# A change to a kernel

A Trainium2 kernel in raw Bass. Each change is traced through the code before it is run; then its result is given, and at the end why.

## The inputs

The reference program's inputs, by name, type and shape:

~~~text
x: float32 [64, 128, 128]
adj: float32 [64, 128, 128]
nodemask: float32 [64, 128]
L0_gnn_W: float32 [128, 128]
L0_gnn_a: float32 [4, 64]
L1_gnn_eps: float32 [1]
L1_gnn_W1: float32 [128, 256]
L1_gnn_b1: float32 [256]
L1_gnn_W2: float32 [256, 128]
L1_gnn_b2: float32 [128]
L2_gnn_weight: float32 [128, 128]
L2_gnn_bias: float32 [128]
L3_gnn_weight: float32 [5, 128, 128]
L3_gnn_w_ih: float32 [384, 128]
L3_gnn_w_hh: float32 [384, 128]
L3_gnn_b_ih: float32 [384]
L3_gnn_b_hh: float32 [384]
~~~

## The kernel

This version passes the check below. Parts that the changes do not touch are left out, as marked.

~~~python
from contextlib import ExitStack
import concourse.bass as bass
from concourse import mybir
from concourse.alu_op_type import AluOpType as ALU
ACT = mybir.ActivationFunctionType
AXIS = mybir.AxisListType
F32 = mybir.dt.float32
F16 = mybir.dt.float16
BF16 = mybir.dt.bfloat16
I32 = mybir.dt.int32
GRAPHS, NODES, DIM = 64, 128, 128
HEADS = 4
HEAD_DIM = DIM // HEADS
HIDDEN = 256
GRU_STEPS = 5
GATES = 3
GROUP = 4
GROUPS = GRAPHS // GROUP
COLS = GROUP * NODES
STREAMS = 2
PAIRS = GROUPS // STREAMS
BANKS = 4
SLOTS = STREAMS * GRU_STEPS
LOOP_FROM = 2
EPS = 1e-5
SLOPE = 0.2
MASKED = -(2.0 ** 120)
LO_ROW = 32
SCALE_EXP = 12
SCORE_EXP = 7
LEAST = 2.0 ** -60
def mm(nc, out, lhsT, rhs, start=True, stop=True):
    return nc.tensor.matmul(out, lhsT, rhs, start=start, stop=stop)
def build(nc, io):
    with ExitStack() as ctx:
        def sb(name, shape, dt=F32):
            return ctx.enter_context(nc.sbuf_tensor(name, shape, dt))
        t = {}
        t["x"] = sb("x_all", [128, GRAPHS, DIM])
        t["edges"] = sb("edges", [128, GRAPHS, NODES], F16)
        t["h0T"] = sb("h0T", [128, GRAPHS, NODES])
        t["ident"] = sb("ident", [128, 128])
        t["ident16"] = sb("ident16", [128, 128], F16)
# ... lines 44 to 55 left out
        t["gru_w"] = sb("gru_w", [128, 2, GRU_STEPS + 1, GATES * DIM], F16)
        t["gates_b"] = sb("gates_b", [128, 9])
        t["mask"] = sb("mask", [128, GRAPHS])
        psum = ctx.enter_context(nc.psum_tensor("psum", [128, STREAMS, BANKS, 512], F32))
        prologue(nc, io, t, psum)
        first_layers(nc, io, t, psum)
        gru_layer(nc, io, t, psum)
B_R, B_Z, B_NZ, B_IN, B_HN, UNSCALE, N_UNSCALE, SCALE, E_UNSCALE = range(9)
def prologue(nc, io, t, psum):
    with ExitStack() as ctx:
        def sb(name, shape, dt=F32):
            return ctx.enter_context(nc.sbuf_tensor(name, shape, dt))
        def sem(name):
            return ctx.enter_context(nc.semaphore(name))
# ... lines 70 to 89 left out
        turned = sem("weights_transposed")
# ... lines 91 to 96 left out
        P = psum[:, :, :, :].rearrange("p s b c -> p (s b) c")
# ... lines 98 to 119 left out
        @block.sync
        def _(sp):
            for out, in_ in loads:
                sp.dma_start(out, in_).then_inc(loaded, 16)
            with nc.allow_non_contiguous_dma(reason="bias vectors of 256 or 384 numbers, one per partition"):
                for out, in_ in columns:
                    sp.dma_start(out, in_).then_inc(loaded, 16)
        @block.gpsimd
        def _(pool):
            for k, eye in enumerate((t["ident"], t["ident16"], t["identb"])):
                pool.memset(eye[:, :], 0.0).then_inc(glink, 1)
                pool.wait_ge(glink, k + 1)
                pool.affine_select(out=eye[:, :], in_=eye[:, :], compare_op=ALU.not_equal, fill=1.0, base=0,
                                   pattern=[[-1, 128]], channel_multiplier=1).then_inc(made, 1)
            pool.memset(ones[:, :], 1.0).then_inc(made, 1)
            links = 3
            for pick, row in ((t["pick_i"], 0), (t["pick_j"], HEADS)):
                pool.memset(pick[:, :, :], 0.0).then_inc(glink, 1)
                links += 1
                for part in (0, LO_ROW):
                    pool.wait_ge(glink, links)
                    pool.affine_select(out=pick[:, :, :], in_=pick[:, :, :], compare_op=ALU.not_equal, fill=1.0,
                                       base=-(row + part), pattern=[[-1, HEADS], [0, 128]],
                                       channel_multiplier=1).then_inc(glink, 1)
                    links += 1
        @block.tensor
        def _(pe):
            pe.wait_ge(made, 4)
            pe.wait_ge(loaded, all_loaded)
            sources = [gw[:, l, :] for l in range(GRU_STEPS)] + [wi[:, k, :] for k in range(GATES)] + \
                      [wh[:, k, :] for k in range(GATES)]
            for k, src in enumerate(sources):
                nc.tensor.transpose(P[:, k // 4, k % 4 * 128:(k % 4 + 1) * 128], src, t["ident"][:, :])
            nc.tensor.transpose(P[:, 2, 384:384 + GRAPHS], nm[:, :], t["ident"][0:64, 0:64]).then_inc(turned, 1)
            pe.wait_ge(kept, 1)
            for l in range(GRU_STEPS):
                last = mm(nc, P[:, 3 + l, 0:GATES * DIM], gwT[:, l, :], wiT[:, :])
            last.then_inc(fused, 1)
            pe.wait_ge(maxed, 1)
            nc.tensor.transpose(P[0:1, 0, 0:128], top[:, 0:1], t["ident"][:, :])
            nc.tensor.transpose(P[0:1, 0, 128:256], top[:, 1:2], t["ident"][:, :]).then_inc(scale_step, 1)
            pe.wait_ge(maxed, 2)
            mm(nc, P[:, 1, 0:2], ones[:, :], top1[:, 0:2]).then_inc(scale_step, 1)
        @block.vector
        def _(dve):
# ... lines 165 to 182 left out
            linked(v.tensor_copy(gb[:, B_IN:B_IN + 1], bi[:, 2:3]))
            dve.wait_ge(turned, 1)
            v.tensor_copy(gwT[:, 0:4, :], P[:, 0, :].rearrange("p (l e) -> p l e", l=4))
            v.tensor_copy(gwT[:, 4, :], P[:, 1, 0:128])
# ... lines 187 to 193 left out
            v.tensor_reduce(top[:, 0:1], gf[:, :, :].rearrange("p l c -> p (l c)"), AXIS.X, ALU.max,
                            apply_absolute_value=True).then_inc(maxed, 1)
            dve.wait_ge(scale_step, 1)
            linked(v.tensor_reduce(top1[:, 2:4], P[0:1, 0, 0:256].rearrange("p (k c) -> p k c", k=2), AXIS.X, ALU.max))
            v.tensor_scalar(top1[:, 0:2], top1[:, 2:4], LEAST, None, ALU.max).then_inc(maxed, 1)
            dve.wait_ge(scale_step, 2)
            for k, (exp, scale, unscale) in enumerate(((SCALE_EXP, gb[:, SCALE:SCALE + 1], gb[:, UNSCALE:UNSCALE + 1]),
# ... lines 201 to 216 left out
def first_layers(nc, io, t, psum):
    with ExitStack() as ctx:
        def one(name, shape, dt=F32):
            return ctx.enter_context(nc.sbuf_tensor(name, shape, dt))
        def two(name, shape, dt=F32):
            return [one(f"{name}{s}", shape, dt) for s in range(2)]
        def sem(name):
            return ctx.enter_context(nc.semaphore(name))
        LAYERS = range(4)
# ... lines 226 to 249 left out
        passed = {e: sem(f"{e}_passed") for e in ("vector", "scalar", "gpsimd")}
# ... lines 251 to 282 left out
        z_psum = [sem(f"z_psum{n}") for n in range(2)]
        z_ready = [sem(f"z_ready{n}") for n in range(2)]
# ... lines 285 to 290 left out
        B_LATE, B_TURN, B_HW, B_WIDE = 4, 5, 6, 7
        P = psum[:, :, :, :].rearrange("p s b c -> p (s b) c")
        BACKS = 4
        class Group:
            def __init__(self, p, q, back):
                self.p, self.q, self.back = p, q, back
                self.number = p * 2 + (q - back)
# ... lines 298 to 310 left out
        def xs(group):
            return t["x"][:, group.all, :]
        def flat(x):
            return x.rearrange("p g n -> p (g n)")
        def slots(eng, slot):
            def one_slot(p, q):
                def at(back):
                    group = Group(p, q, back)
                    return group if group.exists else None
                slot(at)
            for p in range(LOOP_FROM):
                for q in range(2):
                    one_slot(p, q)
            with eng.Fori(LOOP_FROM, GROUPS // 2) as p:
                for q in range(2):
                    one_slot(p, q)
            for q in range(BACKS - 1):
                one_slot(GROUPS // 2, q)
# ... lines 329 to 340 left out
        def _(sp):
            def load(p, first):
                for q in range(2):
                    group = Group(p, q, 0)
                    if not first:
                        sp.wait_ge(x_loaded[q], 16 * p)
                    sp.dma_start(xs(group), io["x"][group.all].rearrange("g n d -> n g d")).then_inc(x_loaded[q], 16)
                    if not first:
                        sp.wait_ge(adjT_psum, group.before(2).count)
                        sp.wait_ge(gone_ready, group.before(2).count)
                        sp.wait_ge(edges_ready, group.before(2).count)
                    sp.dma_start(adj[q][:, :, :], io["adj"][group.all].rearrange("g n m -> n g m"))\
                        .then_inc(adj_loaded[q], 16)
            load(0, True)
            with sp.Fori(1, GROUPS // 2) as p:
                load(p, False)
# ... lines 357 to 379 left out
            def slot(at):
                if at(1):
                    add_self(at(1))
                if at(2):
                    bias(at(2), 1, t["b3"])
                if at(0):
                    less_max(at(0), 0)
                    less_max(at(0), 1)
                    less_max(at(0), 2)
                if at(1):
                    bias(at(1), 0, t["b2"])
                if at(0):
                    less_max(at(0), 3)
                    add_attended(at(0))
# ... lines 394 to 402 left out
                    last = nc.tensor.transpose(P[:, bank, g * 128:(g + 1) * 128], src[:, g, :], t["ident"][:, :])
# ... lines 404 to 438 left out
                    last = nc.tensor.transpose(P[:, g, h * 128:(h + 1) * 128], prob[:, g, h, :], t["ident"][:, :])
# ... lines 440 to 448 left out
            def neighbours(group, n, bank, near, signal):
                pe.wait_ge(y_ready[n + 1], group.count)
                pe.wait_ge(signal, group.count)
                if n == 1:
                    wait_users(pe, (h0T_kept, group.before(1)))
                for g in range(GROUP):
                    last = mm(nc, P[:, bank, g * 128:(g + 1) * 128], y[n + 1][:, g, :], near[:, g, :])
                last.then_inc(z_psum[n], 1)
# ... lines 457 to 481 left out
            def slot(at):
                if at(1):
                    turn_prob(at(1), 2)
                if at(2):
                    out_0(at(2))
                if at(0):
                    turn_y0(at(0))
                if at(1):
                    turn_prob(at(1), 3)
                    for g in range(GROUP):
                        attend(at(1), g)
                if at(0):
                    score_terms(at(0))
                if at(1):
                    turn_adj(at(1))
                if at(3):
                    turn_y3(at(3))
                if at(0):
                    scores(at(0), 0)
                    scores(at(0), 1)
                    scores(at(0), 2)
                if at(2):
                    neighbours(at(2), 1, B_LATE, adjT[at(2).odd], adjT_ready)
                if at(0):
                    scores(at(0), 3)
                    project(at(0))
                if at(2):
                    out_1(at(2))
                if at(1):
                    neighbours(at(1), 0, B_TURN, adjT1[at(1).odd], adjT1_ready)
                if at(0):
                    turn_prob(at(0), 0)
                if at(1):
                    hidden(at(1), 0, B_WIDE)
                    hidden(at(1), 1, B_TURN)
                if at(0):
                    turn_prob(at(0), 1)
            pe.wait_ge(constants, 3)
            slots(pe, slot)
        @block.scalar
        def _(act):
            a = nc.scalar
            wait_apart = apart(act, "scalar")
            def rstd_of(group, n):
                act.wait_ge(var_ready[n], group.count)
                a.activation(log_var[n][:, :], mean_var[n][:, :, 1], ACT.Ln, bias=eps_col[:, 0:1]).then_inc(log_done[n], 1)
                act.wait_ge(log_done[n], group.count)
                a.activation(rstd[n][:, :], log_var[n][:, :], ACT.Exp, scale=-0.5).then_inc(rstd_ready[n], 1)
            def normalise(group, n):
                wait_apart(shift_ready[n], group.count)
# ... lines 532 to 535 left out
            def keep_hT(group):
                act.wait_ge(yT_psum, group.count)
                if group.before(1).exists:
                    act.wait_ge(e_psum, group.before(1).count)
                    act.wait_ge(hW_psum, group.before(1).count)
                a.activation(hT[:, :], P[:, B_TURN, :], ACT.Relu).then_inc(hT_ready, 1)
            def keep_e(group):
                act.wait_ge(e_psum, group.count)
                if group.before(2).exists:
                    act.wait_ge(score_ready, group.before(2).graph_count(GROUP - 1))
                a.copy(e_parts[group.odd][:, :], P[:, B_WIDE, :]).then_inc(e_hi, 1)
            def keep_hW(group):
                act.wait_ge(hW_psum, group.count)
                if group.before(2).exists:
                    act.wait_ge(att_psum, group.before(2).count)
                a.copy(hW[group.odd][:, :, :, 0:HEAD_DIM],
                       P[:, B_HW, :].rearrange("p (g h d) -> p g h d", g=GROUP, h=HEADS)).then_inc(hW_ready, 1)
            def keep_adjT(group):
                act.wait_ge(adjT_psum, group.count)
                if group.before(2).exists:
                    act.wait_ge(z_psum[1], group.before(2).count)
                a.copy(flat(adjT[group.odd][:, :, :]), P[:, B_TURN, :]).then_inc(adjT_ready, 1)
            def slope(group, g):
                act.wait_ge(score_ready, group.graph_count(g))
                a.activation(prob[:, g, :, :].rearrange("p h m -> p (h m)"), P[:, g, :], ACT.Copy, scale=SLOPE)\
                    .then_inc(sloped, 1)
            def exponential(group, g):
                act.wait_ge(shifted, group.graph_count(g))
                a.activation(prob[:, g, :, :], prob[:, g, :, :], ACT.Exp, scale=t["gates_b"][:, E_UNSCALE:E_UNSCALE + 1])\
                    .then_inc(exp_done, 1)
            def keep_probT(group, g):
                act.wait_ge(probT_psum, group.graph_count(g))
                a.copy(probT[:, g, :, :].rearrange("p h n -> p (h n)"), P[:, g, :]).then_inc(probT_act, 1)
            def keep_z(group, n, bank):
                act.wait_ge(z_psum[n], group.count)
                a.copy(flat(zT[n][:, :, :]), P[:, bank, :]).then_inc(z_ready[n], 1)
            def keep_hidden(group, k, bank):
                act.wait_ge(hid_psum[k], group.count)
                a.activation(hid[:, k, :], P[:, bank, :], ACT.Relu, bias=t["b1"][:, k:k + 1]).then_inc(hid_ready[k], 1)
            def slot(at):
                if at(1):
                    exponential(at(1), 1)
                    exponential(at(1), 2)
                if at(2):
                    keep_hidden(at(2), 0, B_WIDE)
                    keep_hidden(at(2), 1, B_TURN)
                if at(0):
                    rstd_of(at(0), 0)
                if at(1):
                    keep_hW(at(1))
                if at(3):
                    rstd_of(at(3), 3)
                if at(1):
                    exponential(at(1), 3)
                    keep_probT(at(1), 0)
                    keep_probT(at(1), 2)
                if at(0):
                    keep_hT(at(0))
                if at(3):
                    normalise(at(3), 3)
                if at(2):
                    rstd_of(at(2), 2)
                if at(0):
                    keep_e(at(0))
                if at(1):
                    keep_adjT(at(1))
                if at(2):
                    normalise(at(2), 2)
                if at(0):
                    slope(at(0), 0)
                    slope(at(0), 1)
                if at(1):
                    rstd_of(at(1), 1)
                if at(0):
                    slope(at(0), 2)
                if at(2):
                    keep_z(at(2), 1, B_LATE)
                if at(1):
                    normalise(at(1), 1)
                if at(0):
                    slope(at(0), 3)
                    exponential(at(0), 0)
                if at(1):
                    keep_z(at(1), 0, B_TURN)
            act.preload_act_table_set("natural_log_exp_and_others")
            act.wait_ge(constants, 3)
            slots(act, slot)
        @block.vector
        def _(dve):
            v = nc.vector
            wait_apart = apart(dve, "vector")
            def moments(group, n, signal, count):
                wait_apart(signal, count)
# ... lines 629 to 655 left out
                v.tensor_scalar(t["edges"][:, group.all, :], adj[group.odd][:, :, :], 0.0, None, ALU.not_equal)\
                    .then_inc(edges_ready, 1)
            def keep_e_lo(group):
                dve.wait_ge(e_hi, group.count)
                v.tensor_tensor(e_parts[group.odd][LO_ROW:2 * LO_ROW, :], P[LO_ROW:2 * LO_ROW, B_WIDE, :],
                                e_parts[group.odd][LO_ROW:2 * LO_ROW, :], ALU.subtract).then_inc(e_lo, 1)
            def leaky(group, g):
                row = prob[:, g, :, :].rearrange("p h m -> p (h m)")
# ... lines 664 to 671 left out
            def divide(group):
# ... lines 673 to 676 left out
                v.tensor_tensor(att[:, :, :, :], sums[:, :, :, 0:HEAD_DIM],
                                rsum[:, :, :].unsqueeze(3).to_broadcast([128, GROUP, HEADS, HEAD_DIM]),
                                ALU.mult).then_inc(att_done, 1)
            def add_out(group, n, bank):
                dve.wait_ge(out_psum[n], group.count)
                dve.wait_ge(biased[n], group.count)
                v.tensor_tensor(xs(group), P[:, bank, :].rearrange("p (g d) -> p g d", g=GROUP), xs(group), ALU.add)\
                    .then_inc(x_added[n], 1)
            def keep_h0T(group):
                dve.wait_ge(h0T_psum, group.count)
                v.tensor_copy(t["h0T"][:, group.all, :], P[:, B_LATE, :].rearrange("p (g n) -> p g n", g=GROUP))\
                    .then_inc(h0T_kept, 1)
            def slot(at):
                if at(1):
                    row_max(at(1), 2)
# ... lines 692 to 734 left out
            slots(dve, slot)
def gru_layer(nc, io, t, psum):
    with ExitStack() as ctx:
        def pair(name, shape, dt=F32):
            return [ctx.enter_context(nc.sbuf_tensor(f"{name}{s}", shape, dt)) for s in range(STREAMS)]
        def sem(name):
            return ctx.enter_context(nc.semaphore(name))
        h = pair("h", [128, COLS])
        hp = pair("h_parts", [128, 2, COLS], F16)
        hn = pair("h_nodes", [128, 2, GROUP, DIM], F16)
        tp = pair("t_parts", [128, 2, COLS], F16)
        r = pair("r", [128, COLS])
        z = pair("z", [128, COLS])
        zc = pair("zc", [128, COLS])
        zh = pair("zh", [128, COLS])
        cand = pair("cand", [128, COLS])
        new = pair("new", [128, COLS])
        out = pair("out", [128, GROUP, DIM])
        hi_ready = sem("hi_ready")
        lo_ready = sem("lo_ready")
        turned = sem("turned")
        nodes_ready = sem("nodes_ready")
        t_psum = sem("t_psum")
        t_hi = sem("t_hi")
        t_lo = sem("t_lo")
        r_psum = sem("r_psum")
        z_psum = sem("z_psum_gru")
        n_psum = sem("n_psum")
        r_ready = sem("r_ready")
        z_ready = sem("z_ready_gru")
        zc_ready = sem("zc_ready")
        zh_ready = sem("zh_ready")
        gated = sem("gated")
        summed = sem("summed")
        cand_ready = sem("cand_ready")
        mixed = sem("mixed")
        h_ready = sem("h_ready")
        back_psum = sem("back_psum")
        out_ready = sem("out_ready")
        stored = [sem(f"stored{s}") for s in range(STREAMS)]
        R, Z, N, T = range(BANKS)
        LAST = SLOTS - STREAMS
        gb = t["gates_b"]
        def col(i):
            return gb[:, i:i + 1]
        def at(p, k):
            return (p - 1, k + SLOTS) if k < 0 else (p + 1, k - SLOTS) if k >= SLOTS else (p, k)
        def nth(p, k):
            return p * SLOTS + (k + 1)
        def group_nth(p, s):
            return p * STREAMS + (s + 1)
        def group(p, s):
            return bass.ds(p * (STREAMS * GROUP) + s * GROUP, GROUP)
        def by_graph(x):
            return x.rearrange("p (g n) -> p g n", g=GROUP)
        def h_in(p, k):
            return t["h0T"][:, group(p, k), :] if k < STREAMS else by_graph(h[k % 2][:, :])
        def pairs(eng, pair_of_slots):
            pair_of_slots(0, False, True)
            with eng.Fori(1, PAIRS - 1) as p:
                pair_of_slots(p, True, True)
            pair_of_slots(PAIRS - 1, True, False)
        block = ctx.enter_context(nc.Block())
        @block.tensor
        def _(pe):
            def gate(bank, which, step, parts, terms, start=False, stop=False):
                for n, (w, m) in enumerate(terms):
                    last = mm(nc, bank, t["gru_w"][:, w, step, which * DIM:(which + 1) * DIM], parts[:, m, :],
                              start and n == 0, stop and n == len(terms) - 1)
                return last
            HI, LO = [(0, 0), (1, 0)], [(0, 1)]
            def back(p, s):
                pe.wait_ge(h_ready, nth(p, LAST + s))
                for g in range(GROUP):
                    last = nc.tensor.transpose(psum[:, s, N, g * 128:(g + 1) * 128], h[s][:, g * 128:(g + 1) * 128],
                                               t["ident"][:, :])
                last.then_inc(back_psum, 1)
            def slot(p, k, before):
                s, step = k % 2, k // 2
                bank = [psum[:, s, b, :] for b in range(BANKS)]
                turn = bank[T].bitcast(F16).rearrange("p (m g c) -> p m g c", m=2, g=GROUP)
                if k < STREAMS and before:
                    back(p - 1, s)
                pe.wait_ge(hi_ready, nth(p, k))
                for g in range(GROUP):
                    nc.tensor.transpose(turn[:, 0, g, :], hp[s][:, 0, g * 128:(g + 1) * 128], t["ident16"][:, :])
                gate(bank[R], 0, GRU_STEPS, hp[s], HI, start=True)
                pe.wait_ge(lo_ready, nth(p, k))
                for g in range(GROUP):
                    last = nc.tensor.transpose(turn[:, 1, g, :], hp[s][:, 1, g * 128:(g + 1) * 128], t["ident16"][:, :])
                last.then_inc(turned, 1)
                gate(bank[R], 0, GRU_STEPS, hp[s], LO)
                gate(bank[Z], 1, GRU_STEPS, hp[s], HI + LO, start=True)
                pe.wait_ge(nodes_ready, nth(p, k))
                for g in range(GROUP):
                    for m in range(2):
                        last = mm(nc, bank[T][:, g * 128:(g + 1) * 128], hn[s][:, m, g, :],
                                  t["edges"][:, p * (STREAMS * GROUP) + (s * GROUP + g), :], m == 0, m == 1)
                last.then_inc(t_psum, 1)
                if k < STREAMS and before:
                    pe.wait_ge(out_ready, group_nth(p - 1, s))
                gate(bank[N], 2, GRU_STEPS, hp[s], HI + LO, start=True, stop=True)
                pe.wait_ge(t_hi, nth(p, k))
                gate(bank[R], 0, step, tp[s], HI)
                gate(bank[Z], 1, step, tp[s], HI[:1])
                pe.wait_ge(t_lo, nth(p, k))
                gate(bank[R], 0, step, tp[s], LO, stop=True).then_inc(r_psum, 1)
                gate(bank[Z], 1, step, tp[s], HI[1:] + LO, stop=True).then_inc(z_psum, 1)
                gate(bank[T], 2, step, tp[s], HI + LO, start=True, stop=True).then_inc(n_psum, 1)
            def pair_of_slots(p, before, after):
                for k in range(SLOTS):
                    slot(p, k, before)
            pairs(pe, pair_of_slots)
            for s in range(STREAMS):
                back(PAIRS - 1, s)
        @block.scalar
        def _(act):
            def candidate(p, k):
                act.wait_ge(summed, nth(p, k))
                nc.scalar.activation(cand[k % 2][:, :], new[k % 2][:, :], ACT.Tanh, bias=col(B_IN), scale=col(UNSCALE))\
                    .then_inc(cand_ready, 1)
            def pair_of_slots(p, before, after):
                for k in range(SLOTS):
                    s = k % 2
                    if k or before:
                        candidate(*at(p, k - 1))
                    act.wait_ge(t_psum, nth(p, k))
                    nc.scalar.copy(tp[s][:, 0, :], psum[:, s, T, :]).then_inc(t_hi, 1)
                    act.wait_ge(r_psum, nth(p, k))
                    nc.scalar.activation(r[s][:, :], psum[:, s, R, :], ACT.Sigmoid, bias=col(B_R), scale=col(UNSCALE))\
                        .then_inc(r_ready, 1)
                    act.wait_ge(z_psum, nth(p, k))
                    nc.scalar.activation(z[s][:, :], psum[:, s, Z, :], ACT.Sigmoid, bias=col(B_Z), scale=col(UNSCALE))\
                        .then_inc(z_ready, 1)
                    nc.scalar.activation(zc[s][:, :], psum[:, s, Z, :], ACT.Sigmoid, bias=col(B_NZ),
                                         scale=col(N_UNSCALE)).then_inc(zc_ready, 1)
            act.preload_act_table_set("sigmoid_and_others")
            pairs(act, pair_of_slots)
            candidate(PAIRS - 1, SLOTS - 1)
        @block.gpsimd
        def _(pool):
            with pool.Fori(0, PAIRS) as p:
                for k in range(SLOTS):
                    s = k % 2
                    pool.wait_ge(z_ready, nth(p, k))
                    pool.tensor_tensor(by_graph(zh[s][:, :]), by_graph(z[s][:, :]), h_in(p, k), ALU.mult)\
                        .then_inc(zh_ready, 1)
                    pool.wait_ge(mixed, nth(p, k))
                    pool.wait_ge(zh_ready, nth(p, k))
                    pool.tensor_tensor(h[s][:, :], cand[s][:, :], zh[s][:, :], ALU.add).then_inc(h_ready, 1)
        @block.vector
        def _(dve):
            v = nc.vector
            def split_hi(p, k):
                hi = hp[k % 2][:, 0, :]
                if k < STREAMS:
                    v.tensor_copy(by_graph(hi), h_in(p, k)).then_inc(hi_ready, 1)
                else:
                    dve.wait_ge(mixed, nth(p, k - STREAMS))
                    dve.wait_ge(zh_ready, nth(p, k - STREAMS))
                    v.tensor_tensor(hi, cand[k % 2][:, :], zh[k % 2][:, :], ALU.add).then_inc(hi_ready, 1)
            def split_lo(p, k):
                if k >= STREAMS:
                    dve.wait_ge(h_ready, nth(p, k - STREAMS))
                dve.wait_ge(hi_ready, nth(p, k))
                v.tensor_tensor(by_graph(hp[k % 2][:, 1, :]), h_in(p, k), by_graph(hp[k % 2][:, 0, :]), ALU.subtract)\
                    .then_inc(lo_ready, 1)
            def add_input(p, k):
                s = k % 2
                dve.wait_ge(gated, nth(p, k))
                dve.wait_ge(n_psum, nth(p, k))
                v.tensor_tensor(new[s][:, :], psum[:, s, T, :], r[s][:, :], ALU.add).then_inc(summed, 1)
            def mix(p, k):
                s = k % 2
                dve.wait_ge(cand_ready, nth(p, k))
                dve.wait_ge(zc_ready, nth(p, k))
                v.tensor_tensor(cand[s][:, :], cand[s][:, :], zc[s][:, :], ALU.mult).then_inc(mixed, 1)
            def finish(p, s):
                dve.wait_ge(back_psum, group_nth(p, s))
                dve.wait_ge(stored[s], 16 * p + 16)
                for g in range(GROUP):
                    graph = p * (STREAMS * GROUP) + (s * GROUP + g)
                    last = v.scalar_tensor_tensor(out[s][:, g, :], psum[:, s, N, g * 128:(g + 1) * 128],
                                                  t["mask"][:, bass.ds(graph, 1)], t["x"][:, graph, :],
                                                  ALU.mult, ALU.add)
                last.then_inc(out_ready, 1)
            def pair_of_slots(p, before, after):
                for k in range(SLOTS):
                    s = k % 2
                    tail = k > 0 or before
                    if tail:
                        add_input(*at(p, k - 1))
                    dve.wait_ge(turned, nth(p, k))
                    v.tensor_copy(hn[s][:, :, :, :].rearrange("p m g c -> p (m g c)"), psum[:, s, T, :].bitcast(F16))\
                        .then_inc(nodes_ready, 1)
                    if k < STREAMS and before:
                        finish(p - 1, s)
                    if tail:
                        mix(*at(p, k - 1))
                    dve.wait_ge(t_hi, nth(p, k))
                    v.tensor_tensor(tp[s][:, 1, :], psum[:, s, T, :], tp[s][:, 0, :], ALU.subtract).then_inc(t_lo, 1)
                    if k + 1 < SLOTS or after:
                        split_hi(*at(p, k + 1))
                        split_lo(*at(p, k + 1))
                    dve.wait_ge(r_ready, nth(p, k))
                    v.scalar_tensor_tensor(r[s][:, :], psum[:, s, N, :], col(B_HN), r[s][:, :], ALU.add, ALU.mult)\
                        .then_inc(gated, 1)
            for s in range(STREAMS):
                dve.sem_inc(stored[s], 16)
            split_hi(0, 0)
            split_lo(0, 0)
            pairs(dve, pair_of_slots)
            add_input(PAIRS - 1, SLOTS - 1)
            mix(PAIRS - 1, SLOTS - 1)
            for s in range(STREAMS):
                finish(PAIRS - 1, s)
        @block.sync
        def _(sp):
            with sp.Fori(0, PAIRS) as p:
                for s in range(STREAMS):
                    sp.wait_ge(out_ready, group_nth(p, s))
                    sp.dma_start(io["out"][group(p, s)].rearrange("g n d -> n g d"), out[s][:, :, :])\
                        .then_inc(stored[s], 16)
            for s in range(STREAMS):
                sp.wait_ge(stored[s], 16 * PAIRS + 16)
NAMES = ["x", "adj", "nodemask", "L0_gnn_W", "L0_gnn_a", "L1_gnn_eps", "L1_gnn_W1", "L1_gnn_b1", "L1_gnn_W2",
         "L1_gnn_b2", "L2_gnn_weight", "L2_gnn_bias", "L3_gnn_weight", "L3_gnn_w_ih", "L3_gnn_w_hh", "L3_gnn_b_ih",
         "L3_gnn_b_hh"]
def kernel(**inputs):
# ... lines 964 to 968 left out
    for name in NAMES:
        a = np.ascontiguousarray(inputs[name])
        arrays[f"in_{name}"] = a
        io[name] = nc.dram_tensor(f"in_{name}", a.shape, mybir.dt.from_np(a.dtype), kind="ExternalInput").ap()
    io["out"] = nc.dram_tensor("out_x", (GRAPHS, NODES, DIM), F32, kind="ExternalOutput").ap()
# ... lines 974 to 977 left out
~~~

## The check

Each version is built for the chip and then run in the instruction-level simulator with its race detector on. The run must end, and the outputs must be finite and agree with the reference within bounds. A version can fail by a data race, a semaphore race, a deadlock, NaN or inf, wrong values, a read of memory that it has not written, or a refusal by the build. The simulator fills memory that was never written with NaN and refuses most reads of bytes that still belong to an earlier tile.

## Change 1, to the kernel above

~~~diff
--- before.py
+++ after.py
@@ -17,8 +17,8 @@
 GROUP = 4
 GROUPS = GRAPHS // GROUP
 COLS = GROUP * NODES
-STREAMS = 2
-PAIRS = GROUPS // STREAMS
+STREAMS = 4
+ROUNDS = GROUPS // STREAMS
 BANKS = 4
 SLOTS = STREAMS * GRU_STEPS
 LOOP_FROM = 2
@@ -56,7 +56,7 @@
         t["gru_w"] = sb("gru_w", [128, 2, GRU_STEPS + 1, GATES * DIM], F16)
         t["gates_b"] = sb("gates_b", [128, 9])
         t["mask"] = sb("mask", [128, GRAPHS])
-        psum = ctx.enter_context(nc.psum_tensor("psum", [128, STREAMS, BANKS, 512], F32))
+        psum = ctx.enter_context(nc.psum_tensor("psum", [128, 2, BANKS, 512], F32))
         prologue(nc, io, t, psum)
         first_layers(nc, io, t, psum)
         gru_layer(nc, io, t, psum)
@@ -735,21 +735,21 @@
             slots(dve, slot)
 def gru_layer(nc, io, t, psum):
     with ExitStack() as ctx:
-        def pair(name, shape, dt=F32):
+        def each(name, shape, dt=F32):
             return [ctx.enter_context(nc.sbuf_tensor(f"{name}{s}", shape, dt)) for s in range(STREAMS)]
         def sem(name):
             return ctx.enter_context(nc.semaphore(name))
-        h = pair("h", [128, COLS])
-        hp = pair("h_parts", [128, 2, COLS], F16)
-        hn = pair("h_nodes", [128, 2, GROUP, DIM], F16)
-        tp = pair("t_parts", [128, 2, COLS], F16)
-        r = pair("r", [128, COLS])
-        z = pair("z", [128, COLS])
-        zc = pair("zc", [128, COLS])
-        zh = pair("zh", [128, COLS])
-        cand = pair("cand", [128, COLS])
-        new = pair("new", [128, COLS])
-        out = pair("out", [128, GROUP, DIM])
+        hp = each("h_parts", [128, 2, COLS], F16)
+        hn = each("h_nodes", [128, 2, GROUP, DIM], F16)
+        tp = each("t_parts", [128, 2, COLS], F16)
+        r = each("r", [128, COLS])
+        z = each("z", [128, COLS])
+        zc = each("zc", [128, COLS])
+        zh = each("zh", [128, COLS])
+        cand = each("cand", [128, COLS])
+        new = each("new", [128, COLS])
+        final = each("final", [128, GROUP, NODES])
+        out = each("out", [128, GROUP, DIM])
         hi_ready = sem("hi_ready")
         lo_ready = sem("lo_ready")
         turned = sem("turned")
@@ -759,6 +759,7 @@
         t_lo = sem("t_lo")
         r_psum = sem("r_psum")
         z_psum = sem("z_psum_gru")
+        h_share = sem("h_share")
         n_psum = sem("n_psum")
         r_ready = sem("r_ready")
         z_ready = sem("z_ready_gru")
@@ -769,194 +770,218 @@
         cand_ready = sem("cand_ready")
         mixed = sem("mixed")
         h_ready = sem("h_ready")
+        passed = {e: sem(f"{e}_passed_gru") for e in ("vector", "gpsimd")}
+        final_kept = sem("final_kept")
         back_psum = sem("back_psum")
         out_ready = sem("out_ready")
         stored = [sem(f"stored{s}") for s in range(STREAMS)]
         R, Z, N, T = range(BANKS)
-        LAST = SLOTS - STREAMS
         gb = t["gates_b"]
         def col(i):
             return gb[:, i:i + 1]
-        def at(p, k):
-            return (p - 1, k + SLOTS) if k < 0 else (p + 1, k - SLOTS) if k >= SLOTS else (p, k)
-        def nth(p, k):
-            return p * SLOTS + (k + 1)
-        def group_nth(p, s):
+        class Slot:
+            def __init__(self, p, i, s, back):
+                self.now = (p, i, s)
+                self.count = p * SLOTS + i * STREAMS + (s - back + 1)
+                self.exists = not (isinstance(p, int) and isinstance(i, int)) or 0 < self.count <= SLOTS * ROUNDS
+                if s < back:
+                    s += STREAMS
+                    if isinstance(i, int) and i == 0:
+                        p, i = p - 1, GRU_STEPS
+                    i = i - 1
+                self.p, self.step, self.s = p, i, s - back
+                self.bank = [psum[:, self.s % 2, b, :] for b in range(BANKS)]
+                self.graph = p * (STREAMS * GROUP) + self.s * GROUP
+        def group_count(p, s):
             return p * STREAMS + (s + 1)
         def group(p, s):
             return bass.ds(p * (STREAMS * GROUP) + s * GROUP, GROUP)
+        def state(slot):
+            return t["h0T"][:, group(slot.p, slot.s), :]
         def by_graph(x):
             return x.rearrange("p (g n) -> p g n", g=GROUP)
-        def h_in(p, k):
-            return t["h0T"][:, group(p, k), :] if k < STREAMS else by_graph(h[k % 2][:, :])
-        def pairs(eng, pair_of_slots):
-            pair_of_slots(0, False, True)
-            with eng.Fori(1, PAIRS - 1) as p:
-                pair_of_slots(p, True, True)
-            pair_of_slots(PAIRS - 1, True, False)
+        def slots(eng, slot):
+            def one_slot(p, i, s, ended):
+                def at(back):
+                    found = Slot(p, i, s, back)
+                    return found if found.exists else None
+                slot(at, s, ended)
+            def later_steps(p):
+                with eng.Fori(1, GRU_STEPS) as i:
+                    for s in range(STREAMS):
+                        one_slot(p, i, s, None)
+            for s in range(STREAMS):
+                one_slot(0, 0, s, None)
+            later_steps(0)
+            with eng.Fori(1, ROUNDS) as p:
+                for s in range(STREAMS):
+                    one_slot(p, 0, s, p - 1)
+                later_steps(p)
+            for s in range(STREAMS):
+                one_slot(ROUNDS, 0, s, ROUNDS - 1)
         block = ctx.enter_context(nc.Block())
         @block.tensor
         def _(pe):
-            def gate(bank, which, step, parts, terms, start=False, stop=False):
-                for n, (w, m) in enumerate(terms):
+            def gate(bank, which, step, parts, start=False, stop=False):
+                for n, (w, m) in enumerate([(0, 0), (1, 0), (0, 1)]):
                     last = mm(nc, bank, t["gru_w"][:, w, step, which * DIM:(which + 1) * DIM], parts[:, m, :],
-                              start and n == 0, stop and n == len(terms) - 1)
+                              start and n == 0, stop and n == 2)
                 return last
-            HI, LO = [(0, 0), (1, 0)], [(0, 1)]
-            def back(p, s):
-                pe.wait_ge(h_ready, nth(p, LAST + s))
-                for g in range(GROUP):
-                    last = nc.tensor.transpose(psum[:, s, N, g * 128:(g + 1) * 128], h[s][:, g * 128:(g + 1) * 128],
-                                               t["ident"][:, :])
+            def turn_parts(now, two_before):
+                turn = now.bank[T].bitcast(F16).rearrange("p (m g c) -> p m g c", m=2, g=GROUP)
+                if two_before:
+                    pe.wait_ge(summed, two_before.count)
+                pe.wait_ge(hi_ready, now.count)
+                for m in range(2):
+                    if m == 1:
+                        pe.wait_ge(lo_ready, now.count)
+                    for g in range(GROUP):
+                        last = nc.tensor.transpose(turn[:, m, g, :], hp[now.s][:, m, g * 128:(g + 1) * 128],
+                                                   t["ident16"][:, :])
+                last.then_inc(turned, 1)
+            def neighbours(now):
+                pe.wait_ge(nodes_ready, now.count)
+                for g in range(GROUP):
+                    for m in range(2):
+                        last = mm(nc, now.bank[T][:, g * 128:(g + 1) * 128], hn[now.s][:, m, g, :],
+                                  t["edges"][:, now.graph + g, :], m == 0, m == 1)
+                last.then_inc(t_psum, 1)
+            def back(p, s, two_before):
+                pe.wait_ge(final_kept, group_count(p, s))
+                if two_before:
+                    pe.wait_ge(gated, two_before.count)
+                else:
+                    pe.wait_ge(out_ready, group_count(p, s - 2))
+                for g in range(GROUP):
+                    last = nc.tensor.transpose(psum[:, s % 2, N, g * 128:(g + 1) * 128],
+                                               final[s][:, g, :], t["ident"][:, :])
                 last.then_inc(back_psum, 1)
-            def slot(p, k, before):
-                s, step = k % 2, k // 2
-                bank = [psum[:, s, b, :] for b in range(BANKS)]
-                turn = bank[T].bitcast(F16).rearrange("p (m g c) -> p m g c", m=2, g=GROUP)
-                if k < STREAMS and before:
-                    back(p - 1, s)
-                pe.wait_ge(hi_ready, nth(p, k))
-                for g in range(GROUP):
-                    nc.tensor.transpose(turn[:, 0, g, :], hp[s][:, 0, g * 128:(g + 1) * 128], t["ident16"][:, :])
-                gate(bank[R], 0, GRU_STEPS, hp[s], HI, start=True)
-                pe.wait_ge(lo_ready, nth(p, k))
-                for g in range(GROUP):
-                    last = nc.tensor.transpose(turn[:, 1, g, :], hp[s][:, 1, g * 128:(g + 1) * 128], t["ident16"][:, :])
-                last.then_inc(turned, 1)
-                gate(bank[R], 0, GRU_STEPS, hp[s], LO)
-                gate(bank[Z], 1, GRU_STEPS, hp[s], HI + LO, start=True)
-                pe.wait_ge(nodes_ready, nth(p, k))
-                for g in range(GROUP):
-                    for m in range(2):
-                        last = mm(nc, bank[T][:, g * 128:(g + 1) * 128], hn[s][:, m, g, :],
-                                  t["edges"][:, p * (STREAMS * GROUP) + (s * GROUP + g), :], m == 0, m == 1)
-                last.then_inc(t_psum, 1)
-                if k < STREAMS and before:
-                    pe.wait_ge(out_ready, group_nth(p - 1, s))
-                gate(bank[N], 2, GRU_STEPS, hp[s], HI + LO, start=True, stop=True)
-                pe.wait_ge(t_hi, nth(p, k))
-                gate(bank[R], 0, step, tp[s], HI)
-                gate(bank[Z], 1, step, tp[s], HI[:1])
-                pe.wait_ge(t_lo, nth(p, k))
-                gate(bank[R], 0, step, tp[s], LO, stop=True).then_inc(r_psum, 1)
-                gate(bank[Z], 1, step, tp[s], HI[1:] + LO, stop=True).then_inc(z_psum, 1)
-                gate(bank[T], 2, step, tp[s], HI + LO, start=True, stop=True).then_inc(n_psum, 1)
-            def pair_of_slots(p, before, after):
-                for k in range(SLOTS):
-                    slot(p, k, before)
-            pairs(pe, pair_of_slots)
-            for s in range(STREAMS):
-                back(PAIRS - 1, s)
+            def slot(at, s, ended):
+                two_before = at(2)
+                if at(0):
+                    turn_parts(at(0), two_before)
+                if at(1):
+                    pe.wait_ge(t_lo, at(1).count)
+                    gate(at(1).bank[R], 0, at(1).step, tp[at(1).s], stop=True).then_inc(r_psum, 1)
+                    gate(at(1).bank[T], 2, at(1).step, tp[at(1).s], start=True, stop=True).then_inc(n_psum, 1)
+                if ended is not None:
+                    back(ended, s, two_before)
+                if at(0):
+                    if two_before:
+                        pe.wait_ge(zc_ready, two_before.count)
+                    gate(at(0).bank[Z], 1, GRU_STEPS, hp[s], start=True)
+                    neighbours(at(0))
+                if at(1):
+                    gate(at(1).bank[Z], 1, at(1).step, tp[at(1).s], stop=True).then_inc(z_psum, 1)
+                if at(0):
+                    if two_before:
+                        pe.wait_ge(r_ready, two_before.count)
+                    gate(at(0).bank[R], 0, GRU_STEPS, hp[s], start=True)
+                    if ended is not None:
+                        pe.wait_ge(out_ready, group_count(ended, s))
+                    gate(at(0).bank[N], 2, GRU_STEPS, hp[s], start=True, stop=True).then_inc(h_share, 1)
+            slots(pe, slot)
         @block.scalar
         def _(act):
-            def candidate(p, k):
-                act.wait_ge(summed, nth(p, k))
-                nc.scalar.activation(cand[k % 2][:, :], new[k % 2][:, :], ACT.Tanh, bias=col(B_IN), scale=col(UNSCALE))\
-                    .then_inc(cand_ready, 1)
-            def pair_of_slots(p, before, after):
-                for k in range(SLOTS):
-                    s = k % 2
-                    if k or before:
-                        candidate(*at(p, k - 1))
-                    act.wait_ge(t_psum, nth(p, k))
-                    nc.scalar.copy(tp[s][:, 0, :], psum[:, s, T, :]).then_inc(t_hi, 1)
-                    act.wait_ge(r_psum, nth(p, k))
-                    nc.scalar.activation(r[s][:, :], psum[:, s, R, :], ACT.Sigmoid, bias=col(B_R), scale=col(UNSCALE))\
+            a = nc.scalar
+            def slot(at, s, ended):
+                if ended is not None:
+                    act.wait_ge(h_ready, ended * SLOTS + (SLOTS + s + 1))
+                    a.copy(final[s][:, :, :], t["h0T"][:, group(ended, s), :]).then_inc(final_kept, 1)
+                if at(0):
+                    act.wait_ge(t_psum, at(0).count)
+                    a.copy(tp[s][:, 0, :], at(0).bank[T]).then_inc(t_hi, 1)
+                if at(1):
+                    one = at(1)
+                    act.wait_ge(z_psum, one.count)
+                    a.activation(z[one.s][:, :], one.bank[Z], ACT.Sigmoid, bias=col(B_Z), scale=col(UNSCALE))\
+                        .then_inc(z_ready, 1)
+                    a.activation(zc[one.s][:, :], one.bank[Z], ACT.Sigmoid, bias=col(B_NZ), scale=col(N_UNSCALE))\
+                        .then_inc(zc_ready, 1)
+                    act.wait_ge(summed, one.count)
+                    a.activation(cand[one.s][:, :], new[one.s][:, :], ACT.Tanh, bias=col(B_IN), scale=col(UNSCALE))\
+                        .then_inc(cand_ready, 1)
+                if at(0):
+                    act.wait_ge(r_psum, at(0).count)
+                    a.activation(r[s][:, :], at(0).bank[R], ACT.Sigmoid, bias=col(B_R), scale=col(UNSCALE))\
                         .then_inc(r_ready, 1)
-                    act.wait_ge(z_psum, nth(p, k))
-                    nc.scalar.activation(z[s][:, :], psum[:, s, Z, :], ACT.Sigmoid, bias=col(B_Z), scale=col(UNSCALE))\
-                        .then_inc(z_ready, 1)
-                    nc.scalar.activation(zc[s][:, :], psum[:, s, Z, :], ACT.Sigmoid, bias=col(B_NZ),
-                                         scale=col(N_UNSCALE)).then_inc(zc_ready, 1)
             act.preload_act_table_set("sigmoid_and_others")
-            pairs(act, pair_of_slots)
-            candidate(PAIRS - 1, SLOTS - 1)
+            slots(act, slot)
         @block.gpsimd
         def _(pool):
-            with pool.Fori(0, PAIRS) as p:
-                for k in range(SLOTS):
-                    s = k % 2
-                    pool.wait_ge(z_ready, nth(p, k))
-                    pool.tensor_tensor(by_graph(zh[s][:, :]), by_graph(z[s][:, :]), h_in(p, k), ALU.mult)\
+            def slot(at, s, ended):
+                if at(0):
+                    now = at(0)
+                    pool.wait_ge(z_ready, now.count)
+                    pool.sem_inc(passed["gpsimd"], 1)
+                    pool.tensor_tensor(by_graph(zh[s][:, :]), by_graph(z[s][:, :]), state(now), ALU.mult)\
                         .then_inc(zh_ready, 1)
-                    pool.wait_ge(mixed, nth(p, k))
-                    pool.wait_ge(zh_ready, nth(p, k))
-                    pool.tensor_tensor(h[s][:, :], cand[s][:, :], zh[s][:, :], ALU.add).then_inc(h_ready, 1)
+                    pool.wait_ge(mixed, now.count)
+                    pool.wait_ge(zh_ready, now.count)
+                    pool.sem_inc(passed["gpsimd"], 1)
+                    pool.tensor_tensor(state(now), by_graph(cand[s][:, :]), by_graph(zh[s][:, :]), ALU.add)\
+                        .then_inc(h_ready, 1)
+            pool.sem_inc(h_ready, STREAMS)
+            slots(pool, slot)
         @block.vector
         def _(dve):
             v = nc.vector
-            def split_hi(p, k):
-                hi = hp[k % 2][:, 0, :]
-                if k < STREAMS:
-                    v.tensor_copy(by_graph(hi), h_in(p, k)).then_inc(hi_ready, 1)
-                else:
-                    dve.wait_ge(mixed, nth(p, k - STREAMS))
-                    dve.wait_ge(zh_ready, nth(p, k - STREAMS))
-                    v.tensor_tensor(hi, cand[k % 2][:, :], zh[k % 2][:, :], ALU.add).then_inc(hi_ready, 1)
-            def split_lo(p, k):
-                if k >= STREAMS:
-                    dve.wait_ge(h_ready, nth(p, k - STREAMS))
-                dve.wait_ge(hi_ready, nth(p, k))
-                v.tensor_tensor(by_graph(hp[k % 2][:, 1, :]), h_in(p, k), by_graph(hp[k % 2][:, 0, :]), ALU.subtract)\
-                    .then_inc(lo_ready, 1)
-            def add_input(p, k):
-                s = k % 2
-                dve.wait_ge(gated, nth(p, k))
-                dve.wait_ge(n_psum, nth(p, k))
-                v.tensor_tensor(new[s][:, :], psum[:, s, T, :], r[s][:, :], ALU.add).then_inc(summed, 1)
-            def mix(p, k):
-                s = k % 2
-                dve.wait_ge(cand_ready, nth(p, k))
-                dve.wait_ge(zc_ready, nth(p, k))
-                v.tensor_tensor(cand[s][:, :], cand[s][:, :], zc[s][:, :], ALU.mult).then_inc(mixed, 1)
             def finish(p, s):
-                dve.wait_ge(back_psum, group_nth(p, s))
+                dve.wait_ge(back_psum, group_count(p, s))
                 dve.wait_ge(stored[s], 16 * p + 16)
                 for g in range(GROUP):
                     graph = p * (STREAMS * GROUP) + (s * GROUP + g)
-                    last = v.scalar_tensor_tensor(out[s][:, g, :], psum[:, s, N, g * 128:(g + 1) * 128],
+                    last = v.scalar_tensor_tensor(out[s][:, g, :], psum[:, s % 2, N, g * 128:(g + 1) * 128],
                                                   t["mask"][:, bass.ds(graph, 1)], t["x"][:, graph, :],
                                                   ALU.mult, ALU.add)
                 last.then_inc(out_ready, 1)
-            def pair_of_slots(p, before, after):
-                for k in range(SLOTS):
-                    s = k % 2
-                    tail = k > 0 or before
-                    if tail:
-                        add_input(*at(p, k - 1))
-                    dve.wait_ge(turned, nth(p, k))
-                    v.tensor_copy(hn[s][:, :, :, :].rearrange("p m g c -> p (m g c)"), psum[:, s, T, :].bitcast(F16))\
+            def slot(at, s, ended):
+                if at(0):
+                    dve.wait_ge(h_ready, at(0).count)
+                    dve.sem_inc(passed["vector"], 1)
+                    v.tensor_copy(by_graph(hp[s][:, 0, :]), state(at(0))).then_inc(hi_ready, 1)
+                if at(2):
+                    two = at(2)
+                    dve.wait_ge(gated, two.count)
+                    dve.wait_ge(n_psum, two.count)
+                    v.tensor_tensor(new[two.s][:, :], two.bank[T], r[two.s][:, :], ALU.add).then_inc(summed, 1)
+                if at(0):
+                    dve.wait_ge(hi_ready, at(0).count)
+                    v.tensor_tensor(by_graph(hp[s][:, 1, :]), state(at(0)), by_graph(hp[s][:, 0, :]), ALU.subtract)\
+                        .then_inc(lo_ready, 1)
+                if at(1):
+                    one = at(1)
+                    dve.wait_ge(t_hi, one.count)
+                    v.tensor_tensor(tp[one.s][:, 1, :], one.bank[T], tp[one.s][:, 0, :], ALU.subtract).then_inc(t_lo, 1)
+                if at(0):
+                    dve.wait_ge(turned, at(0).count)
+                    v.tensor_copy(hn[s][:, :, :, :].rearrange("p m g c -> p (m g c)"), at(0).bank[T].bitcast(F16))\
                         .then_inc(nodes_ready, 1)
-                    if k < STREAMS and before:
-                        finish(p - 1, s)
-                    if tail:
-                        mix(*at(p, k - 1))
-                    dve.wait_ge(t_hi, nth(p, k))
-                    v.tensor_tensor(tp[s][:, 1, :], psum[:, s, T, :], tp[s][:, 0, :], ALU.subtract).then_inc(t_lo, 1)
-                    if k + 1 < SLOTS or after:
-                        split_hi(*at(p, k + 1))
-                        split_lo(*at(p, k + 1))
-                    dve.wait_ge(r_ready, nth(p, k))
-                    v.scalar_tensor_tensor(r[s][:, :], psum[:, s, N, :], col(B_HN), r[s][:, :], ALU.add, ALU.mult)\
+                if at(2):
+                    two = at(2)
+                    dve.wait_ge(cand_ready, two.count)
+                    dve.wait_ge(zc_ready, two.count)
+                    v.tensor_tensor(cand[two.s][:, :], cand[two.s][:, :], zc[two.s][:, :], ALU.mult).then_inc(mixed, 1)
+                if ended is not None:
+                    finish(ended, s)
+                if at(1):
+                    one = at(1)
+                    dve.wait_ge(r_ready, one.count)
+                    dve.wait_ge(h_share, one.count)
+                    v.scalar_tensor_tensor(r[one.s][:, :], one.bank[N], col(B_HN), r[one.s][:, :], ALU.add, ALU.mult)\
                         .then_inc(gated, 1)
             for s in range(STREAMS):
                 dve.sem_inc(stored[s], 16)
-            split_hi(0, 0)
-            split_lo(0, 0)
-            pairs(dve, pair_of_slots)
-            add_input(PAIRS - 1, SLOTS - 1)
-            mix(PAIRS - 1, SLOTS - 1)
-            for s in range(STREAMS):
-                finish(PAIRS - 1, s)
+            slots(dve, slot)
         @block.sync
         def _(sp):
-            with sp.Fori(0, PAIRS) as p:
+            with sp.Fori(0, ROUNDS) as p:
                 for s in range(STREAMS):
-                    sp.wait_ge(out_ready, group_nth(p, s))
+                    sp.wait_ge(out_ready, group_count(p, s))
                     sp.dma_start(io["out"][group(p, s)].rearrange("g n d -> n g d"), out[s][:, :, :])\
                         .then_inc(stored[s], 16)
             for s in range(STREAMS):
-                sp.wait_ge(stored[s], 16 * PAIRS + 16)
+                sp.wait_ge(stored[s], 16 * ROUNDS + 16)
 NAMES = ["x", "adj", "nodemask", "L0_gnn_W", "L0_gnn_a", "L1_gnn_eps", "L1_gnn_W1", "L1_gnn_b1", "L1_gnn_W2",
          "L1_gnn_b2", "L2_gnn_weight", "L2_gnn_bias", "L3_gnn_weight", "L3_gnn_w_ih", "L3_gnn_w_hh", "L3_gnn_b_ih",
          "L3_gnn_b_hh"]
~~~

### Trace

1. Hunks in order.
 - Constants: `STREAMS = 4`, `ROUNDS = 4`, so `SLOTS = 20`; `PAIRS` is gone.
 - `psum` is written as `[128, 2, BANKS, 512]`, the same eight banks.
 - `pair` becomes `each`, with four copies. `h` is dropped, the state lives in `t["h0T"]`, and `final` is new.
 - Semaphores `h_share`, `passed` (2) and `final_kept` are new, and `stored` has four.
 - `Slot` and `slots` replace `at`, `nth` and `pairs`, with nested Fori over round `p` and step `i`.
 - PE, ACT, Pool, DVE and SP bodies are rewritten. Streams s and s+2 share the banks of parity `s % 2`.

2. Space. Old buffers: 11 kinds × 2 × 2048 = 45056 bytes. New: 11 × 4 × 2048 = 90112. Printed persistent tensors: x 32768, edges 16384, h0T 32768, idents 768, gru_w 9216, gates_b 36, mask 256, together 92196. The sum is 182308. The Trainium skill's SBUF page gives about 208 KiB usable, so about 30500 remain for lines 44 to 55. Those are left out; the names used (identb, picks, small weights, biases) are small. The total cannot be closed exactly, but the margin is wide.

3. Slot indexing. `count` at (0,0,0) is 1. Round 1, s=0 is 21, with at(1)=20: `s < back`, i is int 0, so p-1, step 4, s=3. With i a register and s=0, back 2 gives i-1, s=2. At (0,0,1), at(1) is count 1 and at(2) is count 0, which does not exist. Tail p=4: s=0 gives at(0)=81 absent, at(1)=80 and at(2)=79 present; s=1 gives only at(2)=80; s=2 and 3 give none. All 80 slots receive each of their three phases exactly once.

4. Does `h_ready` mean what the waits need? Pool first adds 4, then one per slot. DVE's `wait_ge(h_ready, at(0).count)`: counts 1 to 4 are met by the initial 4; count 5 needs slot 1's update, the same stream's previous step. Count 21 starts round 1, whose h0T group is fresh. The ACT wait for `ended=0, s=0` is 0+20+0+1 = 21, meaning update 17 done, which is stream 0's last step. For ended=3, s=3 it is 84 = 4+80. Exact on both ends. The later increments come from the same Pool stream after its `mixed` waits, so they do not compete with the initial one.

5. Deadlock, middle slot n (names by count). DVE: hi(n) needs update n-4, whose `mixed` came in DVE slot n-2. `summed(n-2)` needs gated(n-2), end of DVE slot n-1, and n_psum(n-2), early PE slot n-1. Then lo(n), then t_lo(n-1), which needs t_hi(n-1), first in ACT slot n-1. PE turns n after these, then closes R and T of n-1. DVE's `turned(n)` is met before that close. PE's neighbours need nodes_ready(n), given next. ACT slot n-1 finishes with summed(n-2) and r_psum(n-1), both already available. DVE's mix needs cand_ready(n-2), from ACT slot n-1, and gated(n-1) needs r_ready(n-1) from that slot's end and h_share(n-1) from PE slot n-1. No cycle.

6. Could a round change add one? In count 21, PE `back(0,0)` waits `final_kept` 1 and gated(19). ACT's final copy leads slot 21; its predecessor slot ends on r_psum(20), which PE issues before `back`. DVE's `finish` follows `turned(21)` and hn, both independent of `back`. N(21) waits `out_ready` 1, while DVE's gated(20) after `finish` needs h_share(20), already given. This also runs forward.

7. First trip: PE slot 1 turns T0, starts Z0, computes neighbours, starts R0 and N0. DVE has no at(1) or at(2), reaches slot 2 with h_ready 4, splits, and produces t_lo(1). ACT in slot 1 parks on r_psum(1), which PE slot 2 gives after t_lo(1). Fine.

8. T bank. Is the sum of n-2 read before turning n overwrites it? `pe.wait_ge(summed, two_before.count)` covers it. hn(n) is read before neighbours through `nodes_ready`. T(n) is read by ACT, then DVE waits t_hi, and PE waits t_lo before gate T. The two readers are serial, and the work in between on PE uses the other parity.

9. R and Z. Both groups stay open from PE slot n to n+1, but only one group is open per bank, so the clearing by a start in another bank does no harm. R(n) waits r_ready(n-2). Z(n) waits only zc_ready(n-2), yet z(n-2) reads the same bank and is issued just before zc. ACT is strict FIFO in the Trainium skill's TensorE page, and zc's completion follows z's, so that read is behind it.

10. N. N(n) has no direct wait on gated(n-2), which reads that bank. `turn_parts` waits summed(n-2), and DVE waited gated(n-2) before that sum. `back` waits gated(n-2) itself; `out_ready` guards N(n) after `finish`. Tail: back(3,0) waits gated(79), back(3,1) waits gated(80), issued in DVE slot s=0 after finish(3,0). back(3,2) and back(3,3) wait out_ready 13 and 14, reads of the same parity. Closed for all four.

11. SBUF reuse across four slots.
 - hp: DVE waited h_share(n-4) in slot n-3. N is the last hp reader, and the Trainium skill says matmuls complete in program order.
 - hn: t_psum(n-4) reaches DVE through t_hi.
 - tp: ACT waited z_psum(n-4), the last gate reading tp; t_hi(n) carries it to DVE.
 - z, zc, zh, cand: update n-4 precedes hi(n) through `h_ready`, and their rewrites follow it.
 - r and new: the reading of r(n-4) is in `summed`, of new(n-4) in `cand_ready`, both before the rewrite.
 - out: `stored[s]` at 16p+16, first met by the initial 16; SP ends at 80, which is 16 + 4×16.
 - final: `back` of the previous round precedes that round's t_psum waits on ACT.

12. The state in place. Pool writes h0T(n) after `mixed(n)`. DVE issued hi(n) and lo(n) two slots before that mix, on its FIFO. Pool's own zh read is behind `zh_ready`. Does Pool's next zh read see the previous write? z_ready(n) descends from hi_ready(n), which followed h_ready of n-4. ACT's final copy reads a group that no later slot writes. Each group is used in its own round only.

13. Same-engine dependencies on DVE: lo waits hi_ready, new waits gated. `mixed` multiplies ACT's cand. Each has its wait.

14. Legality. Pool touches SBUF only. DVE has at most one PSUM input each time. F16 transposes fill 2×4×128×2 = 2048 bytes in aligned pairs. `t["gru_w"][:, w, step, ...]` now has a register step on the stationary operand; the index is inside one partition, values 0 to 4. The Trainium skill does not say a register there is refused. Sigmoid, Tanh and Copy belong to the loaded set. `passed` is only incremented, never waited on.

15. Values. h = cand·zc + zh as before; hi is the rounding of h from h0T, lo its remainder. R, Z, T and N receive the same three products each, in another order. `final[s]` transposed with `ident` supplies `finish`.

16. Weighing. No step leads to a fault. The riskiest new access is Pool's in-place write of `state(now)` in h0T, closed by `pool.wait_ge(mixed, now.count)` behind DVE's split; next is PE's rewrite of shared N, closed by `pe.wait_ge(summed, two_before.count)`. Residual risk lies in register-indexed weights and unseen allocations. The forecast is that this version passes.

Verdict before the run: it passes the check (chance of passing: 84 in 100).

### Result

The version passed the check.

## Why change 1 passed

A near version deadlocked:

~~~text
DeadlockException: Deadlock detected!
simulate(): machine quiescent with 13 timeline(s) still parked — deadlock:
  The program has branches, so an instruction said to be still to come may never run.
  Core 0: PE is stuck at I-3870 (Matmult, kernel.py:853): gated (Sem197) is 80 and must be >= 81. Everything found on this core that adds to it has run; DVE I-4955 (TensorScalarPtr, kernel.py:972) is the last in program order.
  Core 0: DVE is stuck at I-4969 (EventSemaphore, just before kernel.py:935): back_psum (Sem205) is 14 and must be >= 15. PE I-3873 (Matmult, kernel.py:853) would add 1, but comes 3 instructions after I-3870, where PE is stuck; 1 more instruction would add to it.
[cut]
~~~

From that version to this one:

~~~diff
--- before.py
+++ after.py
@@ -847,7 +847,10 @@
                                   t["edges"][:, now.graph + g, :], m == 0, m == 1)
                 last.then_inc(t_psum, 1)
-            def back(p, s):
+            def back(p, s, two_before):
                 pe.wait_ge(final_kept, group_count(p, s))
-                pe.wait_ge(gated, p * SLOTS + (SLOTS + s - 2 + 1))
+                if two_before:
+                    pe.wait_ge(gated, two_before.count)
+                else:
+                    pe.wait_ge(out_ready, group_count(p, s - 2))
                 for g in range(GROUP):
                     last = nc.tensor.transpose(psum[:, s % 2, N, g * 128:(g + 1) * 128],
@@ -863,9 +866,5 @@
                     gate(at(1).bank[T], 2, at(1).step, tp[at(1).s], start=True, stop=True).then_inc(n_psum, 1)
                 if ended is not None:
-                    if s == 2 and not at(0):
-                        pe.wait_ge(out_ready, group_count(ended, 0))
-                    if s == 3 and not at(0):
-                        pe.wait_ge(out_ready, group_count(ended, 1))
-                    back(ended, s)
+                    back(ended, s, two_before)
                 if at(0):
                     if two_before:
~~~

The delicate place is the drain after the last round, where `back` rewrites an N bank shared by streams s and s+2.

There are 80 slots, so `gated` ends at 80. The near version always waited for `p * SLOTS + (SLOTS + s - 2 + 1)`. With p=3 and s=2 that is 60+19+2 = 81, which no slot supplies. The message shows this: PE is stuck with `gated` at 80 needing 81, and DVE needs `back_psum` 15, which is `group_count(3, 2)`, the last of the four transposes of that same `back`.

Here `two_before` is `at(2)`. At (4, 0, 2) and (4, 0, 3) its counts are 81 and 82, and `0 < self.count <= SLOTS * ROUNDS` makes it None. After `final_kept`, PE then waits for `out_ready` 13 or 14 in place of `gated`, the `finish` that last read that bank. For s=0 and s=1 the slots 79 and 80 exist, so the waits are `gated` 79 and 80. In the looped rounds `two_before` always exists, and the bank's earlier `finish` is covered by the `out_ready` wait before `gate(at(0).bank[N], ...)`.

The rule is that a wait must not exceed its total increments. It comes from the code; the message confirms it.

On a chip. No chip run of this version is shown, and a pass in the simulator leaves that open.

The trace in hindsight. The forecast was right. Step 10 decided it: `gated` 79 and 80, then `out_ready` 13 and 14; step 3 gives the missing slots. Three side remarks are false. Step 8, "the work in between on PE uses the other parity": between neighbours(n) and gate T(n), PE also issues R(n) and N(n), same parity but other banks, so T is still safe. Step 12, "Each group is used in its own round only": `a.copy(final[s]...)` with `ended` = p - 1 reads the group during the next round or the drain; `h_ready` orders it. Step 15, "the same three products each, in another order": R and Z each receive six, three from `hp` and three from `tp`, and within each bank the gate products keep their old order; only the order between banks changed, so the values stand. The space sum of step 2 rested on left-out lines 44 to 55, and step 14 left the register-indexed weights open; the result settles both for the build and the simulator.

To carry over. When a pipelined loop gets a drain that reuses shared banks, compute each drain wait's threshold and compare it with the total increments. Where the slot it names does not exist, find which other reader last used the bank and check that its signal is waited for.
